# A change to a kernel

A Trainium2 kernel in Tile for eight cores. Each change is traced through the code before it is run; then its result is given, and at the end why.

## The inputs

From the reference program:

~~~python
kernel_name = 'mk_macaron_d1_jaxref_r8_19b785'
_drawn_inputs = setup_float32
def setup_float32(seed: int=0):
    np.random.seed(seed)
    _w = jnp.asarray
    def _L0_attn_setup():
        import jax, jax.numpy as jnp
        from jax import lax
        import numpy as np
        D_MODEL, D_INNER, D_STATE, D_CONV, DT_RANK = (128, 256, 16, 4, 64)
        B, L = (2, 128)
        key = jax.random.key(0)
        ks = jax.random.split(key, 10)
        s = lambda *sh: 1.0 / np.sqrt(sh[0])
        return {'x': jax.random.normal(ks[0], (B, L, D_MODEL), jnp.float32), 'W_in': jax.random.normal(ks[1], (D_MODEL, 2 * D_INNER), jnp.float32) * s(D_MODEL), 'conv_w': jax.random.normal(ks[2], (D_INNER, D_CONV), jnp.float32) * s(D_CONV), 'conv_b': jax.random.normal(ks[3], (D_INNER,), jnp.float32) * 0.1, 'W_x': jax.random.normal(ks[4], (D_INNER, DT_RANK + 2 * D_STATE), jnp.float32) * s(D_INNER), 'W_dt': jax.random.normal(ks[5], (DT_RANK, D_INNER), jnp.float32) * s(DT_RANK), 'b_dt': jax.random.uniform(ks[6], (D_INNER,), jnp.float32, -4.0, -2.0), 'A_log': jnp.log(jnp.broadcast_to(jnp.arange(1, D_STATE + 1, dtype=jnp.float32), (D_INNER, D_STATE))), 'D_param': jnp.ones((D_INNER,), jnp.float32), 'W_out': jax.random.normal(ks[7], (D_INNER, D_MODEL), jnp.float32) * s(D_INNER)}
    _L0_attn_in = _L0_attn_setup()
    def _L0_ffn_setup():
        import jax, jax.numpy as jnp
        import numpy as np
        B, S, H = (2, 128, 128)
        E, F = (8, 512)
        GATE_TEMP = 0.1
        key = jax.random.key(0)
        ks = jax.random.split(key, 6)
        s_h = 1.0 / np.sqrt(H)
        s_f = 1.0 / np.sqrt(F)
        return {'hidden_states': jax.random.normal(ks[0], (B, S, H), dtype=jnp.float32), 'w_router': jax.random.normal(ks[1], (H, E), dtype=jnp.float32) * s_h, 'w_gating': jax.random.normal(ks[2], (H, E), dtype=jnp.float32) * s_h, 'w_gate': jax.random.normal(ks[3], (E, H, F), dtype=jnp.float32) * s_h, 'w_up': jax.random.normal(ks[4], (E, H, F), dtype=jnp.float32) * s_h, 'w_down': jax.random.normal(ks[5], (E, F, H), dtype=jnp.float32) * s_f}
    _L0_ffn_in = _L0_ffn_setup()
    _d = {'L0_attn_x': _L0_attn_in['x'], 'L0_attn_W_in': _L0_attn_in['W_in'], 'L0_attn_conv_w': _L0_attn_in['conv_w'], 'L0_attn_conv_b': _L0_attn_in['conv_b'], 'L0_attn_W_x': _L0_attn_in['W_x'], 'L0_attn_W_dt': _L0_attn_in['W_dt'], 'L0_attn_b_dt': _L0_attn_in['b_dt'], 'L0_attn_A_log': _L0_attn_in['A_log'], 'L0_attn_D_param': _L0_attn_in['D_param'], 'L0_attn_W_out': _L0_attn_in['W_out'], 'L0_ffn_w_router': _L0_ffn_in['w_router'], 'L0_ffn_w_gating': _L0_ffn_in['w_gating'], 'L0_ffn_w_gate': _L0_ffn_in['w_gate'], 'L0_ffn_w_up': _L0_ffn_in['w_up'], 'L0_ffn_w_down': _L0_ffn_in['w_down']}
    _x0 = _d['L0_attn_x']
    _d['L0_attn_x'] = jax.random.normal(jax.random.fold_in(jax.random.key(0), 1), (4, 1024, 128), dtype=_x0.dtype)
    del _x0
    return _d
def setup_float32(seed=0):
    import zlib
    import numpy as np
    out = dict(_drawn_inputs(seed))
    spreads = {'L0_attn_D_param': (1.0, 0.2)}
    factors = {}
    for name, (base, spread) in spreads.items():
        noise = np.random.default_rng([zlib.crc32(name.encode()), seed]).standard_normal(out[name].shape)
        drawn = base * np.exp(spread * noise) if base else spread * noise
        out[name] = jnp.asarray(drawn.astype(out[name].dtype))
    for name, factor in factors.items():
        out[name] = (out[name] * factor).astype(out[name].dtype)
    return out
def setup_inputs():
    return {k: jnp.asarray(v).astype(jnp.bfloat16) for k, v in setup_float32(0).items()}
~~~

## The kernel

This version passes the check below.

~~~python
import functools
import math
import concourse.bass as bass
import concourse.tile as tile
from concourse import mybir
from concourse.libnrt import (
    TRN2_NUM_CORES_PER_NODE,
    PhysicalAddress,
    get_dma_mask_from_physical,
    logical_to_physical_core_id,
)
BF = mybir.dt.bfloat16
F32 = mybir.dt.float32
AF = mybir.ActivationFunctionType
OP = mybir.AluOpType
AX = mybir.AxisListType
ET = mybir.EngineType
NODE = TRN2_NUM_CORES_PER_NODE
NE, H, F, DI, NS = 8, 128, 512, 256, 16
NCH = 2
RAW = 2
TC = 512
TO = 256
BOTH = ("core_a", "core_b")
def input_shard_spec():
    return {
        "L0_attn_x": (BOTH, None, None),
        "L0_attn_W_dt": (None, "hbm"),
        "L0_attn_b_dt": ("hbm",),
        "L0_attn_A_log": ("hbm", None),
        "L0_attn_D_param": ("hbm",),
    }
@functools.cache
def _phys(base, r, node_id_4):
    return logical_to_physical_core_id(base + r, node_id_4, trn_type="TRN2")
def _route(arm, to_rank, skip=0, count=16):
    base = arm.logical - arm.logical % 8
    dst = _phys(base, to_rank, arm.node_id_4)
    full = get_dma_mask_from_physical(int(arm) % NODE, dst)
    eng = [e for e in range(16) if full >> e & 1 and not skip >> e & 1][:count]
    assert len(eng) == count, (eng, count)
    mask = sum(1 << e for e in eng)
    return PhysicalAddress.from_phys(dst), mask
def _transfer(arm, to_rank, src, dst, sem, skip=0, count=8):
    pa, mask = _route(arm, to_rank, skip, count)
    return bass.RemoteDMATransfer(
        dma_engine_mask=mask,
        srcs=[src],
        dsts=[bass.Dst(dst, rid=pa.rid, pnc=pa.pnc, write_sem=sem.sem)],
        alu_op=bass.HOSTGEN_ALU_COPY,
    ), mask
def kernel(tc: tile.TileContext, ins: dict, outs: list) -> None:
    nc = tc.nc
    out = outs[0]
    I = {k.replace("L0_attn_", "").replace("L0_ffn_", ""): v for k, v in ins.items()}
    from contextlib import ExitStack
    with ExitStack() as es:
        P1 = es.enter_context(tc.sbuf_pool(name="const", bufs=1))
        W2 = es.enter_context(tc.sbuf_pool(name="work", bufs=2))
        W3 = es.enter_context(tc.sbuf_pool(name="work3", bufs=3))
        WA = es.enter_context(tc.sbuf_pool(name="decay", bufs=6))
        W4 = es.enter_context(tc.sbuf_pool(name="work4", bufs=4))
        WD = es.enter_context(tc.sbuf_pool(name="diags", bufs=7))
        PS = es.enter_context(tc.psum_pool(name="ps", bufs=2))
        PS1 = es.enter_context(tc.psum_pool(name="ps1", bufs=1))
        XN = [P1.tile([128, 16 + TC], BF, name=f"XN{c}") for c in range(NCH)]
        Y = [P1.tile([128, 2, TO], BF, name=f"Y{c}") for c in range(NCH)]
        G = [P1.tile([128, 8, 2 * H], BF, name=f"G{c}") for c in range(NCH)]
        for c in range(NCH):
            nc.gpsimd.memset(XN[c][:, 0:16], 0.0)
            nc.vector.memset(G[c][:].rearrange("p r f -> p (r f)").bitcast(F32), 0.0)
        cc = es.enter_context(
            tc.collective(
                replica_groups=[list(range(8))],
                shared_outs=[*(t[:] for t in XN), *(t[:] for t in Y), *(t[:] for t in G)],
                sems=3 * NCH,
            )
        )
        sem_x, sem_y, sem_g = cc.sems[0:NCH], cc.sems[NCH:2 * NCH], cc.sems[2 * NCH:3 * NCH]
        es.enter_context(tc.manual_schedule(engines={ET.Activation, ET.Pool, ET.PE}))
        pid = nc.sync.partition_id()
        hb = nc.sync.snap(pid % 2)
        xin = P1.tile([128, NCH, 2 * H], BF, name="xin")
        xv = I["x"][:, :, :].rearrange("b (c h p j) d -> (b h) p c (j d)", c=NCH, h=2, p=128, j=2)
        nc.sync.dma_start(out=xin[:], in_=xv[bass.ds(hb, 1), :, :, :].rearrange("h p c f -> p (h c) f"))
        wr = P1.tile([128, 2, NE], BF, name="wr")
        nc.scalar.dma_start(out=wr[:, 0, :], in_=I["w_router"][:, :])
        nc.scalar.dma_start(out=wr[:, 1, :], in_=I["w_gating"][:, :])
        wg = P1.tile([128, NE, F], BF, name="wg")
        wu = P1.tile([128, NE, F], BF, name="wu")
        wd = P1.tile([128, NE, 4, H], BF, name="wd")
        for e0, e1 in ((0, 1), (1, 2), (2, 4), (4, 8)):
            nc.sync.dma_start(out=wg[:, e0:e1, :], in_=I["w_gate"][e0:e1, :, :].rearrange("e h f -> h e f"))
            nc.sync.dma_start(out=wu[:, e0:e1, :], in_=I["w_up"][e0:e1, :, :].rearrange("e h f -> h e f"))
            nc.scalar.dma_start(
                out=wd[:, e0:e1].rearrange("p e c h -> p e (c h)"),
                in_=I["w_down"][e0:e1, :, :].rearrange("e (p c) h -> p e (c h)", c=4),
            )
        ohb = nc.sync.snap(1 - hb)
        win = P1.tile([128, 3, 128], BF, name="win")
        wiv = I["W_in"][:, :].rearrange("h (q d) -> q h d", d=128)
        cwv = I["conv_w"][:, :].rearrange("(q d) k -> q (d k)", q=2)
        cwb = P1.tile([128, 2, 128, 4], BF, name="cwb")
        cb = P1.tile([1, 2, 128], BF, name="cb")
        cbc = P1.tile([128, 2], BF, name="cbc")
        cbv = I["conv_b"][:].rearrange("(q d) -> q d", q=2)
        wx = P1.tile([128, 2, 96], BF, name="wx")
        wxv = I["W_x"][:, :].rearrange("(q d) c -> q d c", q=2)
        for i, r in ((0, hb), (1, ohb)):
            nc.sync.dma_start(out=win[:, i, :], in_=wiv[bass.ds(r, 1), :, :].rearrange("q h d -> h (q d)"))
            nc.sync.dma_start(
                out=cwb[:, i].rearrange("p d k -> p (d k)"),
                in_=cwv[bass.ds(r, 1), :].rearrange("q f -> (q f)").partition_broadcast(128),
            )
            nc.sync.dma_start(out=cb[:, i, :], in_=cbv[bass.ds(r, 1), :])
            nc.sync.dma_start(out=cbc[:, i:i + 1], in_=cbv[bass.ds(r, 1), :].rearrange("q d -> d q"))
            nc.sync.dma_start(out=wx[:, i, :], in_=wxv[bass.ds(r, 1), :, :].rearrange("q d c -> d (q c)"))
        nc.sync.dma_start(
            out=win[:, 2, :], in_=wiv[bass.ds(nc.sync.snap(hb + 2), 1), :, :].rearrange("q h d -> h (q d)")
        )
        wdt = P1.tile([64, 128], BF, name="wdt")
        nc.sync.dma_start(out=wdt[:], in_=I["W_dt"][:, :])
        bdt = P1.tile([128, 1], BF, name="bdt")
        nc.sync.dma_start(out=bdt[:], in_=I["b_dt"][:].rearrange("(d o) -> d o", o=1))
        alog = P1.tile([128, NS], BF, name="alog")
        nc.sync.dma_start(out=alog[:], in_=I["A_log"][:, :])
        dpb = P1.tile([128, 1], BF, name="dpb")
        nc.sync.dma_start(out=dpb[:], in_=I["D_param"][:].rearrange("(d o) -> d o", o=1))
        wo = P1.tile([128, 2, H], BF, name="wo")
        nc.sync.dma_start(out=wo[:], in_=I["W_out"][:, :].rearrange("(s d) h -> d s h", s=2))
        mhalf = P1.tile([128, 4], F32, name="mhalf")
        nc.gpsimd.memset(mhalf[:], -0.5)
        ident = P1.tile([128, 128], BF, name="ident")
        nc.gpsimd.memset(ident[:], 1.0)
        nc.gpsimd.affine_select(
            out=ident[:], in_=ident[:], pattern=[[1, 128]], compare_op=OP.is_equal, fill=0.0,
            base=0, channel_multiplier=-1,
        )
        base = P1.tile([128, 2, 2, NE], F32, name="base")
        nc.gpsimd.memset(base[:, :, 0], math.e)
        nc.gpsimd.memset(base[:, :, 1], math.exp(10.0))
        ones = P1.tile([1, TC], BF, name="ones")
        nc.gpsimd.memset(ones[:], 1.0)
        def diag(out, in_, n):
            nc.gpsimd.affine_select(
                out=out, in_=in_.unsqueeze(2).to_broadcast([128, n, 128]),
                pattern=[[0, n], [1, 128]], compare_op=OP.is_equal, fill=0.0, base=0, channel_multiplier=-1,
            )
        def busy(lhs, rhs, n, cols):
            for i in range(n):
                nc.tensor.matmul(warm[:, 0:cols], lhs, rhs, start=True, stop=True)
        warm = PS1.tile([128, TC], F32, name="warm", tag="py")
        busy(ident[:], ident[:].unsqueeze(1).to_broadcast([128, 2, 128]), 22, 256)
        K = {}
        def variance(X):
            st = W2.tile([128, 2, 6], F32, name="st")
            mv = W2.tile([128, 2, 2], F32, name="mv")
            for j in range(2):
                nc.vector.bn_stats(st[:, j], X[:, j])
                nc.vector.bn_aggr(mv[:, j], st[:, j])
            ve = W2.tile([128, 2], F32, name="ve")
            nc.vector.tensor_scalar(ve[:], mv[:, :, 1], 1e-5, None, op0=OP.add)
            return mv, ve
        def normalize(X, stats):
            mv, ve = stats
            rs = W2.tile([128, 2], F32, name="rs")
            nc.gpsimd.tensor_tensor(rs[:], ve[:], mhalf[:, 0:2], op=OP.pow)
            xn = W3.tile([128, 2, H], BF, name="xn")
            for j in range(2):
                nc.vector.tensor_scalar(
                    xn[:, j], X[:, j], mv[:, j, 0:1], rs[:, j:j + 1], op0=OP.subtract, op1=OP.mult
                )
            return xn
        def chain(shape, dt, name):
            if K.get("free"):
                return PS1.tile(shape, dt, name=name, tag="py")
            return PS.tile(shape, dt, name=name, tag="m")
        def transposed(xn):
            pt = chain([128, 2, 128], BF, "pt")
            for j in range(2):
                nc.tensor.transpose(pt[:, j], xn[:, j], ident[:])
            return pt
        def flip(P):
            pt = transposed(P["xn"])
            P["xT"] = W2.tile([128, 2, 128], BF, name="xT")
            nc.vector.tensor_copy(P["xT"][:], pt[:])
        def logits(P):
            xT = P["xT"]
            pl = chain([128, 2, 2, NE], F32, "pl")
            for j in range(2):
                nc.tensor.matmul(pl[:, j], xT[:, j], wr[:], start=True, stop=True)
            mx = W2.tile([128, 2, 2], F32, name="mx")
            nc.vector.tensor_reduce(mx[:], pl[:], axis=AX.X, op=OP.max)
            lg = W2.tile([128, 2, 2, NE], F32, name="lg")
            nc.vector.tensor_tensor(
                lg[:], pl[:], mx[:].unsqueeze(3).to_broadcast([128, 2, 2, NE]), op=OP.subtract
            )
            P["lg"] = lg
        def weigh(P, on_pool=False):
            lg = P["lg"]
            ex = W2.tile([128, 2, 2, NE], F32, name="ex")
            if on_pool:
                nc.gpsimd.tensor_tensor(ex[:], base[:], lg[:], op=OP.pow)
            else:
                nc.scalar.activation(ex[:, :, 0], lg[:, :, 0], AF.Exp)
                nc.scalar.activation(ex[:, :, 1], lg[:, :, 1], AF.Exp, scale=10.0)
            sm = W2.tile([128, 2, 2], F32, name="sm")
            nc.vector.tensor_reduce(sm[:], ex[:], axis=AX.X, op=OP.add)
            pp = W2.tile([128, 2, NE], F32, name="pp")
            nc.vector.tensor_tensor(pp[:], ex[:, :, 0], ex[:, :, 1], op=OP.mult)
            sp = W2.tile([128, 2], F32, name="sp")
            nc.vector.tensor_reduce(sp[:], pp[:], axis=AX.X, op=OP.add)
            ss = W2.tile([128, 2], F32, name="ss")
            nc.vector.tensor_tensor(ss[:], sm[:, :, 0], sm[:, :, 1], op=OP.mult)
            nc.vector.scalar_tensor_tensor(ss[:], ss[:], 1e-9, sp[:], op0=OP.mult, op1=OP.add)
            rc = W2.tile([128, 2], F32, name="rc")
            nc.vector.reciprocal(rc[:], ss[:])
            cw = W2.tile([128, NE, 2], F32, name="cw")
            nc.vector.scalar_tensor_tensor(
                cw[:].rearrange("p e j -> p j e"), pp[:], 0.5, rc[:].unsqueeze(2).to_broadcast([128, 2, NE]),
                op0=OP.mult, op1=OP.mult,
            )
            dc = W2.tile([128, NE - RAW, 2, 128], BF, name="dc")
            for ep in range(RAW // 2, NE // 2):
                diag(
                    dc[:, 2 * ep - RAW:2 * ep + 2 - RAW].rearrange("p e j t -> p (e j) t"),
                    cw[:, 2 * ep:2 * ep + 2].rearrange("p e j -> p (e j)"), 4,
                )
            P["xe"] = W2.tile([128, NE - RAW, TO], BF, name="xe")
            P.update(dc=dc, cw=cw)
        def scale(P, ep):
            pb = PS.tile([128, 2, 2, 128], F32, name="pb", tag="m")
            for k in range(2):
                for j in range(2):
                    nc.tensor.matmul(pb[:, k, j], P["xn"][:, j], P["dc"][:, 2 * ep + k - RAW, j], start=True, stop=True)
            P["pb", ep] = pb
        def scaled(P, ep):
            nc.scalar.copy(
                P["xe"][:, 2 * ep - RAW:2 * ep + 2 - RAW, :], P["pb", ep][:].rearrange("p k j t -> p k (j t)")
            )
        def ffn(P, X, hooks):
            xf = P["xT"][:].rearrange("p j t -> p (j t)")
            P["X"] = X
            hidden = {}
            def down(i):
                e, cp = divmod(i, 2)
                if i == 0:
                    P["both"] = PS1.tile([128, 2, 2, H], F32, name="acc")
                    P["acc"] = P["both"][:, 0]
                    P["raw", 0] = P["both"][:, 1]
                if e == 1 and cp == 0:
                    P["raw", 1] = PS.tile([128, 2, H], F32, name="raw", tag="m")[:]
                to, first, last = (P["raw", e], e, e) if e < RAW else (P["acc"], RAW, NE - 1)
                for k in range(2):
                    c = 2 * cp + k
                    for j in range(2):
                        nc.tensor.matmul(
                            to[:, j], hidden[i][:, k, j * 128:(j + 1) * 128], wd[:, e, c, :],
                            start=(e == first and c == 0 and j == 0), stop=(e == last and c == 3 and j == 1),
                        )
            for i in range(2 * NE):
                e, cp = divmod(i, 2)
                for f in hooks.get(i, ()):
                    f()
                g = PS.tile([128, 2, TO], F32, name="g")
                u = PS.tile([128, 2, TO], F32, name="u")
                for k in range(2):
                    wsl = slice(2 * cp + k, F, 4)
                    nc.tensor.matmul(g[:, k], wg[:, e, wsl], xf, start=True, stop=True)
                for k in range(2):
                    wsl = slice(2 * cp + k, F, 4)
                    nc.tensor.matmul(
                        u[:, k], wu[:, e, wsl], xf if e < RAW else P["xe"][:, e - RAW, :], start=True, stop=True
                    )
                sg = W4.tile([128, 2, TO], BF, name="sg")
                nc.scalar.activation(sg[:], g[:], AF.Silu)
                hh = W4.tile([128, 2, TO], BF, name="hh")
                nc.vector.tensor_tensor(hh[:], u[:], sg[:], op=OP.mult)
                hidden[i] = hh
                if i >= 2:
                    down(i - 2)
                yield
            for i in (2 * NE - 2, 2 * NE - 1):
                down(i)
                yield
        def fold(P, e):
            R = W2.tile([128, 2, H], F32, name="XR")
            for j in range(2):
                nc.vector.scalar_tensor_tensor(
                    R[:, j], P["raw", e][:, j], P["cw"][:, e, j:j + 1], P["X"][:, j], op0=OP.mult, op1=OP.add
                )
            P["X"] = R[:]
        def back(P, R):
            nc.vector.tensor_tensor(R[:], P["acc"], P["X"], op=OP.add)
        def send_x(c, xn2):
            pt = transposed(xn2)
            xs = W2.tile([128, TO], BF, name="xs")
            nc.vector.tensor_copy(xs[:].rearrange("h (p j) -> h j p", j=2), pt[:])
            for arm in tc.SwitchCoreId([ET.Pool]):
                r = arm.logical % 8
                at = 16 + (r % 2) * TO
                t1, m1 = _transfer(arm, r, xs[:], XN[c][:, at:at + TO], sem_x[c])
                t2, m2 = _transfer(arm, r ^ 1, xs[:], XN[c][:, at:at + TO], sem_x[c], skip=m1)
                cc.remote_dma_fused([t1, t2])
        def mamba_setup():
            Aneg = P1.tile([128, NS], F32, name="Aneg")
            af = P1.tile([128, NS], F32, name="af")
            nc.gpsimd.tensor_copy(af[:], alog[:])
            nc.gpsimd.tensor_tensor(Aneg[:], base[:, 0, 0, 0:1].to_broadcast([128, NS]), af[:], op=OP.pow)
            nc.gpsimd.tensor_scalar(Aneg[:], Aneg[:], -1.0, None, op0=OP.mult)
            cbf = P1.tile([128, 2], F32, name="cbf")
            nc.gpsimd.tensor_copy(cbf[:], cbc[:])
            bdtf = P1.tile([128, 1], F32, name="bdtf")
            nc.gpsimd.tensor_copy(bdtf[:], bdt[:])
            diagD = P1.tile([128, 128], BF, name="diagD")
            nc.gpsimd.tensor_tensor(diagD[:], ident[:], dpb[:, 0:1].to_broadcast([128, 128]), op=OP.mult)
            wh = P1.tile([128, 3, 128], BF, name="wh")
            nc.gpsimd.tensor_scalar(wh[:], win[:], 0.5, None, op0=OP.mult)
            cbh = P1.tile([1, 2, 128], BF, name="cbh")
            nc.gpsimd.tensor_scalar(cbh[:], cb[:], 0.5, None, op0=OP.mult)
            wk = P1.tile([128, 2, 4, 128], BF, name="wk")
            for i in range(2):
                for k in range(4):
                    nc.gpsimd.tensor_tensor(wk[:, i, k, :], wh[:, i, :], cwb[:, i, :, k], op=OP.mult)
            K.update(Aneg=Aneg, bdtf=bdtf, diagD=diagD, wh=wh, cbh=cbh, cbf=cbf, wk=wk)
        def dt_weights():
            pw = PS.tile([64, 2, 128], BF, name="pw", tag="m")
            for i in range(2):
                nc.tensor.transpose(pw[:, i], wx[:, i, 0:64], ident[:])
            wxT = P1.tile([64, 2, 128], BF, name="wxT")
            nc.vector.tensor_copy(wxT[:], pw[:])
            pv = PS.tile([128, 2, 128], F32, name="pv", tag="m")
            for i in range(2):
                nc.tensor.matmul(pv[:, i], wxT[:, i], wdt[:], start=True, stop=True)
            wc = P1.tile([128, 2, 128], BF, name="wc")
            nc.vector.tensor_copy(wc[:], pv[:])
            K.update(wc=wc)
        def silu2(out, p, by_tanh, bias=0.0):
            if by_tanh:
                th = W2.tile([128, TC], BF, name="th")
                nc.scalar.activation(th[:], p[:], AF.Tanh)
                nc.vector.scalar_tensor_tensor(out, th[:], 1.0, p[:], op0=OP.add, op1=OP.mult)
            else:
                nc.scalar.activation(out, p[:], AF.Silu, scale=2.0, bias=bias)
        def prefix(c, S):
            xc = P1.tile([128, 2, TC], BF, name=f"xc{c}")
            sz = P1.tile([128, TC], BF, name=f"sz{c}")
            bc = P1.tile([128, 32, 4], BF, name=f"bc{c}")
            S.update(xc=xc, sz=sz, bc=bc, dg={})
            T = {}
            def arrive():
                cc.wait_inc(sem_x[c], 16, acquire=[XN[c][:, 16:16 + TC]])
                if c + 1 < NCH:
                    nc.gpsimd.tensor_copy(XN[c + 1][:, 13:16], XN[c][:, 16 + TC - 3:16 + TC])
            def conv(i, k0, k1):
                if k0 == 0:
                    T[i] = PS.tile([128, TC], F32, name="pc", tag="m")
                    if c:
                        nc.tensor.matmul(T[i][:], K["cbh"][:, i], ones[:], start=True, stop=False)
                for k in range(k0, k1):
                    nc.tensor.matmul(
                        T[i][:], K["wk"][:, i, k, :], XN[c][:, 13 + k:13 + k + TC],
                        start=(c == 0 and k == 0), stop=(k == 3),
                    )
            def act(i):
                silu2(xc[:, i], T[i], c > 0, 0.0 if c else K["cbf"][:, i:i + 1])
            def z():
                T[2] = PS.tile([128, TC], F32, name="pz", tag="m")
                nc.tensor.matmul(T[2][:], K["wh"][:, 2], XN[c][:, 16:16 + TC], start=True, stop=True)
            def actz():
                silu2(sz[:], T[2], c > 0)
            def project_bc():
                pbc = PS.tile([128, 4, 32], F32, name="pbc", tag="m")
                for j in range(4):
                    for i in range(2):
                        nc.tensor.matmul(
                            pbc[:, j], xc[:, i, j * 128:(j + 1) * 128], wx[:, i, 64:96], start=(i == 0), stop=(i == 1)
                        )
                nc.vector.tensor_copy(bc[:].rearrange("p n j -> p j n"), pbc[:])
            def project_dt():
                S["pdt"] = PS.tile([128, TC], F32, name="pdt", tag="m")
                for i in range(2):
                    nc.tensor.matmul(S["pdt"][:], K["wc"][:, i], xc[:, i], start=(i == 0), stop=(i == 1))
            return {
                "arrive": arrive, "a": lambda: conv(0, 0, 2), "b": lambda: conv(0, 2, 4), "z": z, "actz": actz,
                "c": lambda: conv(1, 0, 2), "d": lambda: conv(1, 2, 4), "act0": lambda: act(0), "act1": lambda: act(1),
                "bc": project_bc, "dt": project_dt,
            }
        def bcdiag(S, k):
            dg = WD.tile([128, 2, 2, 4, 128], BF, name="dg")
            for w in range(2):
                diag(
                    dg[:, w].rearrange("p n j t -> p (n j) t"),
                    S["bc"][:, 16 * w + 2 * k:16 * w + 2 * k + 2, :].rearrange("p n j -> p (n j)"), 8,
                )
            S["dg"][k] = dg
        def steps(c, S):
            dt = P1.tile([128, TC], F32, name=f"dt{c}")
            nc.scalar.activation(dt[:], S["pdt"][:], AF.Softplus, bias=K["bdtf"][:, 0:1])
            dtx = W2.tile([128, TC], BF, name="dtx")
            nc.vector.tensor_tensor(dtx[:], dt[:], S["xc"][:, 0], op=OP.mult)
            S.update(dt=dt, dtx=dtx, dA={})
        def flip_dtx(c, S):
            ptx = PS.tile([128, 4, 128], BF, name="ptx", tag="m")
            for j in range(4):
                nc.tensor.transpose(ptx[:, j], S["dtx"][:, j * 128:(j + 1) * 128], ident[:])
            dtxT = P1.tile([128, 4, 128], BF, name=f"dtxT{c}")
            nc.vector.tensor_copy(dtxT[:], ptx[:])
            S["dtxT"] = dtxT
        def decay(S, n):
            dA = WA.tile([128, TC], F32, name="dA")
            nc.scalar.activation(dA[:], S["dt"][:], AF.Exp, scale=K["Aneg"][:, n:n + 1])
            S["dA"][n] = dA
        LEAD = 4
        def inputs(S, n):
            pb = PS.tile([128, 4, 128], F32, name="pB", tag="g")
            for j in range(4):
                nc.tensor.matmul(pb[:, j], S["dtxT"][:, j], S["dg"][n // 2][:, 0, n % 2, j], start=True, stop=True)
            S["pB", n] = pb
        def outputs(S, n):
            for j in range(4):
                nc.tensor.matmul(
                    S["py"][:, j * 128:(j + 1) * 128], S["hT", n][:, j], S["dg"][n // 2][:, 1, n % 2, j], start=False,
                    stop=(n == NS - 1 and j == 3),
                )
        def skip(S):
            S["py"] = PS1.tile([128, TC], F32, name="py")
            nc.tensor.matmul(S["py"][:], K["diagD"][:], S["xc"][:, 0], start=True, stop=False)
        def scans(c, S, prev, hooks):
            S["h"] = {}
            inputs(S, 0)
            if c == 0:
                skip(S)
            for n in range(NS):
                if n + 1 < NS:
                    inputs(S, n + 1)
                for f in hooks.get(n, ()):
                    f()
                if c + 1 < NCH:
                    hc = P1.tile([128, TC], BF, name=f"h{c}_{n}")
                else:
                    hc = W3.tile([128, TC], BF, name="hc")
                S["h"][n] = hc
                nc.vector.tensor_tensor_scan(
                    out=hc[:], data0=S["dA"].pop(n)[:], data1=S.pop(("pB", n))[:].rearrange("p j t -> p (j t)"),
                    initial=0.0 if prev is None else prev["h"][n][:, TC - 1:TC], op0=OP.mult, op1=OP.add,
                )
                ph = PS.tile([128, 4, 128], BF, name="ph", tag="u")
                for j in range(4):
                    nc.tensor.transpose(ph[:, j], hc[:, j * 128:(j + 1) * 128], ident[:])
                if n + LEAD < NS:
                    decay(S, n + LEAD)
                hT = W4.tile([128, 4, 128], BF, name="hT")
                nc.scalar.copy(hT[:], ph[:])
                S["hT", n] = hT
                if n == 1 and prev is not None:
                    skip(S)
                    outputs(S, 0)
                elif n > 1 or (n == 1 and prev is None):
                    outputs(S, n - 1)
        def send_y(c, S):
            yg = W2.tile([128, TC], BF, name="yg")
            nc.vector.tensor_tensor(yg[:], S["py"][:], S["sz"][:], op=OP.mult)
            for arm in tc.SwitchCoreId([ET.Pool]):
                r = arm.logical % 8
                hbs = r % 2
                t1, m1 = _transfer(arm, r, yg[:, hbs * TO:(hbs + 1) * TO], Y[c][:, hbs], sem_y[c])
                t2, m2 = _transfer(arm, r ^ 1, yg[:, (1 - hbs) * TO:(2 - hbs) * TO], Y[c][:, hbs], sem_y[c], skip=m1)
                cc.remote_dma_fused([t1, t2])
        X2 = [P1.tile([128, 2, H], F32, name=f"X2_{c}") for c in range(NCH)]
        def project(c, X1):
            cc.wait_inc(sem_y[c], 16, acquire=[Y[c][:]])
            po = chain([128, 2, H], F32, "po")
            for j in range(2):
                for s in range(2):
                    nc.tensor.matmul(po[:, j], Y[c][:, s, j:TO:2], wo[:, s], start=(s == 0), stop=(s == 1))
            nc.vector.tensor_tensor(X2[c][:], po[:], X1[:], op=OP.add)
        ov = out[:, :, :].rearrange("b (c h p j) d -> c h p b (j d)", c=NCH, h=2, p=128, j=2)
        def send_out(c, P):
            X3 = P1.tile([128, 2, H], BF, name=f"X3_{c}")
            back(P, X3)
            for arm in tc.SwitchCoreId([ET.Pool]):
                r = arm.logical % 8
                t1, _ = _transfer(arm, 0, X3[:].rearrange("p j d -> p (j d)"), G[c][:, r], sem_g[c], count=8)
                cc.remote_dma_fused([t1])
        def store(c):
            for arm in tc.SwitchCoreId([ET.Pool]):
                if arm.logical % 8 == 0:
                    cc.wait_inc(sem_g[c], 8 * 8, acquire=[G[c][:]])
            gv = G[c][:].rearrange("p (b h) f -> h p b f", h=2)
            nc.sync.dma_start(out=ov[c, 0], in_=gv[0])
            (nc.scalar if c == NCH - 1 else nc.sync).dma_start(out=ov[c, 1], in_=gv[1])
        xin4 = xin[:].rearrange("p c (j d) -> p c j d", j=2)
        X1 = [P1.tile([128, 2, H], F32, name=f"X1_{c}") for c in range(NCH)]
        S = [{}, {}]
        def at(f, *args):
            return functools.partial(f, *args)
        def run(gen, n=18):
            for _ in range(n):
                next(gen, None)
        def silu_table(i):
            nc.scalar.activation(dummy[:, i:i + 1], mhalf[:, 0:1], AF.Silu)
        dummy = P1.tile([128, 2], F32, name="dummy")
        P = [{}, {}, {}, {}]
        V = [variance(xin4[:, c]) for c in range(NCH)]
        for c in range(NCH):
            P[c]["xn"] = normalize(xin4[:, c], V[c])
        for c in range(NCH):
            flip(P[c])
            logits(P[c])
        weigh(P[0])
        weigh(P[1])
        silu_table(0)
        f1a = ffn(P[0], xin4[:, 0], {
            2: [at(scale, P[0], 1)], 3: [at(scaled, P[0], 1)], 4: [at(scale, P[0], 2), at(fold, P[0], 0)],
            5: [at(scaled, P[0], 2)], 6: [at(scale, P[0], 3), at(fold, P[0], 1)], 7: [at(scaled, P[0], 3), mamba_setup],
            9: [at(scale, P[1], 1)], 10: [at(scaled, P[1], 1), dt_weights], 11: [at(scale, P[1], 2)],
            12: [at(scaled, P[1], 2)], 13: [at(scale, P[1], 3)], 14: [at(scaled, P[1], 3)],
        })
        run(f1a, 2)
        busy(ident[:], P[0]["xT"][:].rearrange("p j t -> p (j t)"), 12, 256)
        run(f1a, 14)
        pre = prefix(0, S[0])
        N = {}
        def residual(c):
            back(P[c], X1[c])
            N["v", c] = variance(X1[c])
        def norm2(c):
            N[c] = normalize(X1[c], N["v", c])
        f1b = ffn(P[1], xin4[:, 1], {
            2: [at(residual, 0)], 3: [at(norm2, 0)], 4: [at(fold, P[1], 0)],
            5: [lambda: send_x(0, N[0])], 6: [at(fold, P[1], 1)],
            8: [pre["arrive"], pre["a"]], 9: [pre["b"], pre["c"]], 10: [pre["d"], pre["act0"]], 11: [pre["act1"], pre["z"]],
            12: [pre["actz"], pre["bc"]], 13: [at(bcdiag, S[0], 0)], 14: [at(bcdiag, S[0], 1), pre["dt"]],
            15: [at(bcdiag, S[0], 2)],
        })
        run(f1b, 1)
        run(f1a, 1)
        run(f1b, 1)
        run(f1a, 1)
        run(f1b, 14)
        steps(0, S[0])
        run(f1b, 2)
        flip_dtx(0, S[0])
        residual(1)
        bcdiag(S[0], 3)
        for n in range(LEAD):
            decay(S[0], n)
        norm2(1)
        bcdiag(S[0], 4)
        pre = prefix(1, S[1])
        scans(0, S[0], None, {
            3: [lambda: send_x(1, N[1]), at(bcdiag, S[0], 5)], 4: [at(bcdiag, S[0], 6)],
            5: [at(bcdiag, S[0], 7), pre["arrive"]], 6: [pre["a"]], 7: [pre["b"]], 8: [pre["act0"], pre["c"]],
            9: [pre["d"]], 10: [pre["act1"], pre["z"]], 11: [pre["actz"], pre["bc"]],
            12: [pre["dt"], at(bcdiag, S[1], 0)], 13: [at(steps, 1, S[1]), at(bcdiag, S[1], 1)],
            14: [at(decay, S[1], 0), at(bcdiag, S[1], 2)], 15: [at(decay, S[1], 1), at(flip_dtx, 1, S[1])],
        })
        decay(S[1], 2)
        decay(S[1], 3)
        def f2_residual(c):
            project(c, X1[c])
            N["f", c] = variance(X2[c])
        def f2_norm(c):
            P[2 + c]["xn"] = normalize(X2[c][:], N["f", c])
        scans(1, S[1], S[0], {
            0: [at(bcdiag, S[1], 3)], 1: [at(outputs, S[0], NS - 1), at(send_y, 0, S[0]), at(bcdiag, S[1], 4)],
            4: [at(bcdiag, S[1], 5), at(f2_residual, 0)], 5: [at(f2_norm, 0)], 6: [at(bcdiag, S[1], 6)],
            8: [at(flip, P[2]), at(bcdiag, S[1], 7)], 10: [at(logits, P[2])],
            13: [at(weigh, P[2]), at(silu_table, 1)],
        })
        K["free"] = True
        f2a = ffn(P[2], X2[0][:], {
            1: [at(outputs, S[1], NS - 1), at(send_y, 1, S[1])],
            3: [at(scale, P[2], 1)], 4: [at(scaled, P[2], 1), at(scale, P[2], 2), at(fold, P[2], 0)],
            5: [at(scaled, P[2], 2), at(f2_residual, 1)], 6: [at(scale, P[2], 3), at(fold, P[2], 1)],
            7: [at(scaled, P[2], 3), at(f2_norm, 1)], 10: [at(flip, P[3])], 12: [at(logits, P[3])], 14: [at(weigh, P[3])],
        })
        run(f2a, 16)
        def early(c):
            send_out(c, P[2 + c])
        f2b = ffn(P[3], X2[1][:], {
            2: [at(early, 0)], 3: [at(scale, P[3], 1)],
            4: [at(scaled, P[3], 1), at(scale, P[3], 2), at(fold, P[3], 0)],
            5: [at(scaled, P[3], 2)], 6: [at(scale, P[3], 3), at(fold, P[3], 1)], 7: [at(scaled, P[3], 3)],
            9: [at(store, 0)],
        })
        run(f2b, 1)
        run(f2a, 1)
        run(f2b, 1)
        run(f2a, 1)
        run(f2b)
        send_out(1, P[3])
        store(1)
~~~

## The check

Each version is built for the chip and then run in the instruction-level simulator with its race detector on. The run must end, and the outputs must be finite and agree with the reference within bounds. A version can fail by a data race, a semaphore race, a deadlock, NaN or inf, wrong values, a read of memory that it has not written, or a refusal by the build. The simulator fills memory that was never written with NaN and refuses most reads of bytes that still belong to an earlier tile. Tile gives a tile its slot at its first write; tiles of one tag take their slots in the order in which the code first writes them, while other ready work may be reordered; a deadlock over slots is found when the kernel is built.

## Change 1, to the kernel above

~~~diff
--- before.py
+++ after.py
@@ -161,10 +161,12 @@
             ve = W2.tile([128, 2], F32, name="ve")
             nc.vector.tensor_scalar(ve[:], mv[:, :, 1], 1e-5, None, op0=OP.add)
             return mv, ve
-        def normalize(X, stats):
-            mv, ve = stats
+        def rstd(V):
             rs = W2.tile([128, 2], F32, name="rs")
-            nc.gpsimd.tensor_tensor(rs[:], ve[:], mhalf[:, 0:2], op=OP.pow)
+            nc.gpsimd.tensor_tensor(rs[:], V[1][:], mhalf[:, 0:2], op=OP.pow)
+            return V[0], rs
+        def normalize(X, V):
+            mv, rs = V
             xn = W3.tile([128, 2, H], BF, name="xn")
             for j in range(2):
                 nc.vector.tensor_scalar(
@@ -181,14 +183,18 @@
                 nc.tensor.transpose(pt[:, j], xn[:, j], ident[:])
             return pt
         def flip(P):
-            pt = transposed(P["xn"])
+            P["pt"] = transposed(P["xn"])
+        def flipped(P):
             P["xT"] = W2.tile([128, 2, 128], BF, name="xT")
-            nc.vector.tensor_copy(P["xT"][:], pt[:])
+            nc.vector.tensor_copy(P["xT"][:], P["pt"][:])
         def logits(P):
             xT = P["xT"]
             pl = chain([128, 2, 2, NE], F32, "pl")
             for j in range(2):
                 nc.tensor.matmul(pl[:, j], xT[:, j], wr[:], start=True, stop=True)
+            P["pl"] = pl
+        def exponents(P):
+            pl = P["pl"]
             mx = W2.tile([128, 2, 2], F32, name="mx")
             nc.vector.tensor_reduce(mx[:], pl[:], axis=AX.X, op=OP.max)
             lg = W2.tile([128, 2, 2, NE], F32, name="lg")
@@ -196,14 +202,16 @@
                 lg[:], pl[:], mx[:].unsqueeze(3).to_broadcast([128, 2, 2, NE]), op=OP.subtract
             )
             P["lg"] = lg
-        def weigh(P, on_pool=False):
+        def exps(P, on_pool=False):
             lg = P["lg"]
-            ex = W2.tile([128, 2, 2, NE], F32, name="ex")
+            P["ex"] = ex = W2.tile([128, 2, 2, NE], F32, name="ex")
             if on_pool:
                 nc.gpsimd.tensor_tensor(ex[:], base[:], lg[:], op=OP.pow)
             else:
                 nc.scalar.activation(ex[:, :, 0], lg[:, :, 0], AF.Exp)
                 nc.scalar.activation(ex[:, :, 1], lg[:, :, 1], AF.Exp, scale=10.0)
+        def weigh(P):
+            ex = P["ex"]
             sm = W2.tile([128, 2, 2], F32, name="sm")
             nc.vector.tensor_reduce(sm[:], ex[:], axis=AX.X, op=OP.add)
             pp = W2.tile([128, 2, NE], F32, name="pp")
@@ -327,8 +335,10 @@
             pw = PS.tile([64, 2, 128], BF, name="pw", tag="m")
             for i in range(2):
                 nc.tensor.transpose(pw[:, i], wx[:, i, 0:64], ident[:])
-            wxT = P1.tile([64, 2, 128], BF, name="wxT")
-            nc.vector.tensor_copy(wxT[:], pw[:])
+            K["wxT"] = P1.tile([64, 2, 128], BF, name="wxT")
+            nc.vector.tensor_copy(K["wxT"][:], pw[:])
+        def dt_weights2():
+            wxT = K["wxT"]
             pv = PS.tile([128, 2, 128], F32, name="pv", tag="m")
             for i in range(2):
                 nc.tensor.matmul(pv[:, i], wxT[:, i], wdt[:], start=True, stop=True)
@@ -423,44 +433,45 @@
                     S["py"][:, j * 128:(j + 1) * 128], S["hT", n][:, j], S["dg"][n // 2][:, 1, n % 2, j], start=False,
                     stop=(n == NS - 1 and j == 3),
                 )
-        def skip(S):
-            S["py"] = PS1.tile([128, TC], F32, name="py")
+        def skip(c, S):
+            S["py"] = PS1.tile([128, TC], F32, name="py", tag="py" if c else "acc")
             nc.tensor.matmul(S["py"][:], K["diagD"][:], S["xc"][:, 0], start=True, stop=False)
-        def scans(c, S, prev, hooks):
-            S["h"] = {}
-            inputs(S, 0)
-            if c == 0:
-                skip(S)
-            for n in range(NS):
-                if n + 1 < NS:
-                    inputs(S, n + 1)
-                for f in hooks.get(n, ()):
+        def scans(hooks):
+            inputs(S[0], 0)
+            skip(0, S[0])
+            for m in range(NCH * NS):
+                c, n = divmod(m, NS)
+                if n == 0:
+                    S[c]["h"] = {}
+                for f in hooks.get(m, ()):
                     f()
+                if m + 1 < NCH * NS:
+                    inputs(S[(m + 1) // NS], (m + 1) % NS)
                 if c + 1 < NCH:
                     hc = P1.tile([128, TC], BF, name=f"h{c}_{n}")
                 else:
                     hc = W3.tile([128, TC], BF, name="hc")
-                S["h"][n] = hc
+                S[c]["h"][n] = hc
                 nc.vector.tensor_tensor_scan(
-                    out=hc[:], data0=S["dA"].pop(n)[:], data1=S.pop(("pB", n))[:].rearrange("p j t -> p (j t)"),
-                    initial=0.0 if prev is None else prev["h"][n][:, TC - 1:TC], op0=OP.mult, op1=OP.add,
+                    out=hc[:], data0=S[c]["dA"].pop(n)[:],
+                    data1=S[c].pop(("pB", n))[:].rearrange("p j t -> p (j t)"),
+                    initial=S[c - 1]["h"][n][:, TC - 1:TC] if c else 0.0, op0=OP.mult, op1=OP.add,
                 )
                 ph = PS.tile([128, 4, 128], BF, name="ph", tag="u")
                 for j in range(4):
                     nc.tensor.transpose(ph[:, j], hc[:, j * 128:(j + 1) * 128], ident[:])
                 if n + LEAD < NS:
-                    decay(S, n + LEAD)
+                    decay(S[c], n + LEAD)
                 hT = W4.tile([128, 4, 128], BF, name="hT")
                 nc.scalar.copy(hT[:], ph[:])
-                S["hT", n] = hT
-                if n == 1 and prev is not None:
-                    skip(S)
-                    outputs(S, 0)
-                elif n > 1 or (n == 1 and prev is None):
-                    outputs(S, n - 1)
+                S[c]["hT", n] = hT
+                if m >= 2:
+                    outputs(S[(m - 2) // NS], (m - 2) % NS)
+        def gate_y(S):
+            S["yg"] = W2.tile([128, TC], BF, name="yg")
+            nc.vector.tensor_tensor(S["yg"][:], S["py"][:], S["sz"][:], op=OP.mult)
         def send_y(c, S):
-            yg = W2.tile([128, TC], BF, name="yg")
-            nc.vector.tensor_tensor(yg[:], S["py"][:], S["sz"][:], op=OP.mult)
+            yg = S["yg"]
             for arm in tc.SwitchCoreId([ET.Pool]):
                 r = arm.logical % 8
                 hbs = r % 2
@@ -503,19 +514,23 @@
         dummy = P1.tile([128, 2], F32, name="dummy")
         P = [{}, {}, {}, {}]
         V = [variance(xin4[:, c]) for c in range(NCH)]
+        V = [rstd(v) for v in V]
         for c in range(NCH):
             P[c]["xn"] = normalize(xin4[:, c], V[c])
         for c in range(NCH):
             flip(P[c])
+            flipped(P[c])
             logits(P[c])
-        weigh(P[0])
-        weigh(P[1])
+            exponents(P[c])
+        for c in range(NCH):
+            exps(P[c])
+            weigh(P[c])
         silu_table(0)
         f1a = ffn(P[0], xin4[:, 0], {
             2: [at(scale, P[0], 1)], 3: [at(scaled, P[0], 1)], 4: [at(scale, P[0], 2), at(fold, P[0], 0)],
             5: [at(scaled, P[0], 2)], 6: [at(scale, P[0], 3), at(fold, P[0], 1)], 7: [at(scaled, P[0], 3), mamba_setup],
             9: [at(scale, P[1], 1)], 10: [at(scaled, P[1], 1), dt_weights], 11: [at(scale, P[1], 2)],
-            12: [at(scaled, P[1], 2)], 13: [at(scale, P[1], 3)], 14: [at(scaled, P[1], 3)],
+            12: [at(scaled, P[1], 2), dt_weights2], 13: [at(scale, P[1], 3)], 14: [at(scaled, P[1], 3)],
         })
         run(f1a, 2)
         busy(ident[:], P[0]["xT"][:].rearrange("p j t -> p (j t)"), 12, 256)
@@ -526,7 +541,7 @@
             back(P[c], X1[c])
             N["v", c] = variance(X1[c])
         def norm2(c):
-            N[c] = normalize(X1[c], N["v", c])
+            N[c] = normalize(X1[c], rstd(N["v", c]))
         f1b = ffn(P[1], xin4[:, 1], {
             2: [at(residual, 0)], 3: [at(norm2, 0)], 4: [at(fold, P[1], 0)],
             5: [lambda: send_x(0, N[0])], 6: [at(fold, P[1], 1)],
@@ -549,40 +564,41 @@
         norm2(1)
         bcdiag(S[0], 4)
         pre = prefix(1, S[1])
-        scans(0, S[0], None, {
-            3: [lambda: send_x(1, N[1]), at(bcdiag, S[0], 5)], 4: [at(bcdiag, S[0], 6)],
-            5: [at(bcdiag, S[0], 7), pre["arrive"]], 6: [pre["a"]], 7: [pre["b"]], 8: [pre["act0"], pre["c"]],
-            9: [pre["d"]], 10: [pre["act1"], pre["z"]], 11: [pre["actz"], pre["bc"]],
-            12: [pre["dt"], at(bcdiag, S[1], 0)], 13: [at(steps, 1, S[1]), at(bcdiag, S[1], 1)],
-            14: [at(decay, S[1], 0), at(bcdiag, S[1], 2)], 15: [at(decay, S[1], 1), at(flip_dtx, 1, S[1])],
-        })
-        decay(S[1], 2)
-        decay(S[1], 3)
         def f2_residual(c):
             project(c, X1[c])
             N["f", c] = variance(X2[c])
+        def f2_rstd(c):
+            N["f", c] = rstd(N["f", c])
         def f2_norm(c):
             P[2 + c]["xn"] = normalize(X2[c][:], N["f", c])
-        scans(1, S[1], S[0], {
-            0: [at(bcdiag, S[1], 3)], 1: [at(outputs, S[0], NS - 1), at(send_y, 0, S[0]), at(bcdiag, S[1], 4)],
-            4: [at(bcdiag, S[1], 5), at(f2_residual, 0)], 5: [at(f2_norm, 0)], 6: [at(bcdiag, S[1], 6)],
-            8: [at(flip, P[2]), at(bcdiag, S[1], 7)], 10: [at(logits, P[2])],
-            13: [at(weigh, P[2]), at(silu_table, 1)],
+        scans({
+            3: [lambda: send_x(1, N[1]), at(bcdiag, S[0], 5)], 4: [at(bcdiag, S[0], 6)],
+            5: [at(bcdiag, S[0], 7), pre["arrive"], pre["a"]], 6: [pre["b"]], 7: [pre["act0"], pre["c"]],
+            8: [pre["d"]], 9: [pre["act1"], pre["z"]], 10: [pre["actz"]], 11: [pre["bc"], at(bcdiag, S[1], 0)],
+            12: [pre["dt"], at(steps, 1, S[1]), at(bcdiag, S[1], 1)],
+            13: [at(decay, S[1], 0)], 14: [at(decay, S[1], 1), at(bcdiag, S[1], 2)],
+            15: [at(flip_dtx, 1, S[1]), at(decay, S[1], 2), at(decay, S[1], 3)],
+            16: [at(skip, 1, S[1]), at(bcdiag, S[1], 3)], 18: [at(gate_y, S[0]), at(send_y, 0, S[0]), at(bcdiag, S[1], 4)],
+            20: [at(bcdiag, S[1], 5)], 21: [at(f2_residual, 0)], 22: [at(f2_rstd, 0), at(f2_norm, 0), at(bcdiag, S[1], 6)],
+            24: [at(flip, P[2]), at(flipped, P[2]), at(bcdiag, S[1], 7)], 25: [at(logits, P[2]), at(exponents, P[2])],
+            28: [at(exps, P[2]), at(weigh, P[2]), at(silu_table, 1)],
         })
         K["free"] = True
+        es.enter_context(tc.manual_schedule(engines={ET.DVE}))
+        def early(c):
+            send_out(c, P[2 + c])
         f2a = ffn(P[2], X2[0][:], {
-            1: [at(outputs, S[1], NS - 1), at(send_y, 1, S[1])],
+            1: [at(outputs, S[1], NS - 2)], 2: [at(outputs, S[1], NS - 1), at(gate_y, S[1]), at(send_y, 1, S[1])],
             3: [at(scale, P[2], 1)], 4: [at(scaled, P[2], 1), at(scale, P[2], 2), at(fold, P[2], 0)],
-            5: [at(scaled, P[2], 2), at(f2_residual, 1)], 6: [at(scale, P[2], 3), at(fold, P[2], 1)],
-            7: [at(scaled, P[2], 3), at(f2_norm, 1)], 10: [at(flip, P[3])], 12: [at(logits, P[3])], 14: [at(weigh, P[3])],
+            5: [at(scaled, P[2], 2), at(f2_residual, 1)], 6: [at(scale, P[2], 3), at(fold, P[2], 1), at(f2_rstd, 1)],
+            7: [at(scaled, P[2], 3), at(f2_norm, 1)], 8: [at(flip, P[3])], 9: [at(flipped, P[3])],
+            10: [at(logits, P[3])], 11: [at(exponents, P[3]), at(exps, P[3], True)],
         })
         run(f2a, 16)
-        def early(c):
-            send_out(c, P[2 + c])
         f2b = ffn(P[3], X2[1][:], {
-            2: [at(early, 0)], 3: [at(scale, P[3], 1)],
-            4: [at(scaled, P[3], 1), at(scale, P[3], 2), at(fold, P[3], 0)],
-            5: [at(scaled, P[3], 2)], 6: [at(scale, P[3], 3), at(fold, P[3], 1)], 7: [at(scaled, P[3], 3)],
+            2: [at(early, 0), at(weigh, P[3])], 3: [at(scale, P[3], 1)],
+            4: [at(scaled, P[3], 1), at(fold, P[3], 0)], 5: [at(scale, P[3], 2)],
+            6: [at(scaled, P[3], 2), at(fold, P[3], 1)], 7: [at(scale, P[3], 3)], 8: [at(scaled, P[3], 3)],
             9: [at(store, 0)],
         })
         run(f2b, 1)
~~~

### Trace

1. Hunks in order.
 - `rstd` split from `normalize`: tags `rs`, `ve`, `mv`, same shapes.
 - `flip`/`flipped`, `logits`/`exponents`, `exps`/`weigh`: split at PSUM `pt`, PSUM `pl` and SBUF `ex`.
 - `dt_weights` split: `pw` then `pv`, tag `m`, `wxT` kept in `K`.
 - `skip(c, S)`: chunk 0's `py` moves to tag `acc`.
 - `scans`: one loop of 32 trips, hooks before `inputs`, `outputs` lagging by two.
 - `gate_y` split from `send_y`.
 - Hook tables: renumbered.
 - `manual_schedule` for DVE entered after the scans.
 - f2a/f2b tables: `exps(P[3], True)` on Pool, `weigh(P[3])` in f2b.

2. Names of the splits. `V = [rstd(v) for v in V]` makes pairs (`mv`, `rs`), which `mv, rs = V` unpacks. `norm2` wraps `rstd(N["v", c])`. `f2_rstd` rewrites `N["f", c]` before `f2_norm`: hook 22 lists them in that order, and f2a has them at 6 and 7. `rstd` reads `V[1]`, which is `ve`. At the start two `mv`, `ve` and `rs` tiles are live against two buffers, so they fit.

3. Initial tag `m`, two slots. The order is pt0, pl0, pt1, pl1. pt1 takes pt0's slot after `flipped(P[0])`, and pl1 takes pl0's after `exponents(P[0])`. Both reads precede in program order.

4. `dt_weights2` at f1a hook 12. The tag order is pb(9), pw(10), pb(11), pv(12), pb(13). pv takes pw's slot, read by the copy at 10. The pb of 13 takes the slot of 11's pb, read by `scaled` at 12. `K["wxT"]` is set at 10, and `wc` is first read by `project_dt` in f1b.

5. PSUM banks: tags m, g, u at two each, plus `py` and `acc`, make 8. Is `acc` the same tag as ffn's `name="acc"`? The default tag is the name, as the existing pair `name="g"` and `tag="g"` also assumes. Both tiles are 2048 bytes. Chunk 0's `py` in `acc` follows `residual(1)`, which reads `P[1]["acc"]` before the scans. The next `acc` is in f2a at i=2, in `down(0)`, while `gate_y(S[0])` is at m=18. Chunk 1's `py` at m=16 follows `warm`, last written by the 12-matmul `busy`.

6. Accumulation. The Trainium skill's PSUM page states that a start matmul clears a whole bank's bits on the quadrants it writes. Could another start land in either `py` bank mid-group? In the scans `chain` uses tag `m`, because `K["free"]` is set only afterwards. In f2a the first `chain` is `po` at hook 5, after `gate_y(S[1])` at 2. Each `skip` writes all 512 columns with `start=True`, so later `start=False` writes add.

7. Trips of the merged loop.
 - m=0: inputs(S0,1) and scan 0. m=1: no outputs. m=2: outputs(S0,0).
 - m=15: hooks run `flip_dtx(1)`, then `inputs(S[1], 0)` reads `dtxT` and dg0, made at 11.
 - m=16: `skip(1)`; scan uses `S[0]["h"][0]`; outputs(S0,14). m=17: outputs(S0,15), stop set.
 - m=18: `gate_y(S[0])`, then outputs(S1,0), after its `skip`.
 - m=31: no inputs; outputs(S1,13). f2a hook 1 gives 14, hook 2 gives 15 and then `gate_y(S[1])`.
 Every n is added once for each chunk.

8. Small rings in the loop. hT: written at m, read at m+2, so three live against four. ph: two slots, read the same trip. pB: `inputs` for m+1 takes the slot of m-1, whose scan came earlier. hc of chunk 1 is read by its own trip's transposes, three slots.

9. dg ring, 7 slots. Does any `bcdiag` need a slot that a later `outputs` frees?
 - S0 dg7 at m=5 needs dg0's last reader, outputs(1) at m=3.
 - S1 dg0 at 11 needs S0 dg1, outputs(3) at 5. S1 dg1 at 12 needs m=7; dg2 at 14 needs m=9.
 - dg3 at 16 needs 11; dg4 at 18 needs 13; dg5 at 20 needs 15; dg6 at 22 needs 17.
 - dg7 at 24 needs S1 dg0, outputs(S1,1) at 19.
 Every release comes earlier. Production is in time too: inputs(S1,2k) runs at m=15+2k, so dg3 is needed at 21 (made 16) and dg7 at 29 (made 24).

10. dA ring, 6 slots. S0's last decay is at m=11. S1's decay 0 at 13 takes the slot of S0's 10, scanned at 10; decay 3 at 15 takes that of S0's 13, scanned at 13. `steps` at 12 creates `S["dA"]` and `dt` before them. S1's decay 4 at m=16 takes S0's 14.

11. Tag `m` in the loop. Order: pt(3), pc0(5), pc1(7), pz(9), pbc(11), pdt(12), ptx(15), po(21), pt(24), pl(25). pz takes pc0's slot (act0 at 7); pbc takes pc1's (act1 at 9); pdt takes pz's (actz at 10); ptx takes pbc's (copied at 11); po takes pdt's (Softplus at 12). Conv finishes k=3 at 6 and 8, ahead of its activations. `xc` halves precede `bc` and `dt`.

12. Cross-core waits. `arrive` waits 16 on `sem_x[1]` at m=5; all cores send at m=3, and two transfers of 8 engines arrive. Its neighbour on Pool, `bcdiag(S[0],7)`, depends on PE at m=3, before PE can stall in `a`. `sem_y[0]` is waited at 21, sent at 18. `sem_y[1]` is waited at f2a 5, sent at 2. No wait precedes its send.

13. f2a `py` tag: po(5) read at 5, pt(8) read by `flipped` at 9, pl(10) read by `exponents` at 11. Reads precede each next first write. `exps(P[3], True)` has SBUF F32 operands `base`, `lg`, `ex`, legal for Pool. `base` holds e at index 0 and e^10 at index 1 of the router/gating axis, matching `exp(lg)` and `exp(10*lg)`. `lg` is at most 0, so nothing overflows.

14. f2b: `early(0)` at 2 reads P[2]'s acc before `down(0)` opens the new one; f2a's last down ran before. `weigh(P[3])` at 2 precedes `scale` at 3 and `fold` at 4. xe: e=2 read at i=4 (scaled at 4), e=4 at i=8 (6), e=6 at i=12 (8). Tag m: pb1(3), raw1(4), pb2(5), pb3(7). pb2 follows scaled 1; pb3 at 7 comes after `scaled` 2 and `fold` 1, both at 6. raw1 completes in `down(3)` at i=5.

15. DVE in program order from f2a on. Could that close a cycle with ACT, Pool and PE, also ordered? Steps 13 and 14 show, for the slots they trace, the release ahead of its reuse in code order, and the producer ahead of its consumer, so those edges point forward. How a second `manual_schedule` context combines with the first is not printed; no fault can be drawn from it.

16. Weighing: no fault found on any printed line. The riskiest new access is chunk 0's `py` in the `acc` bank, closed by `residual(1)` before the scans and `gate_y(S[0])` at 18 before `down(0)`. The forecast is a pass, with remaining doubt on the nested scheduling context.

Verdict before the run: it passes the check (chance of passing: 87 in 100).

### Result

The version passed the check.

## Why change 1 passed

A near version read memory that it had not written, or went out of bounds:

~~~text
concourse.bass_interp.WorkerFailure: Worker process crashed during simulation: 1 (exit code 1), 2 (exit code 1), 5 (exit code 1), 6 (exit code 1)
Worker 1 raised RuntimeError: Attempt to read data for sbuf tensor xe_4646 (id: 363) accessed memory that's potentially conflicting with
- xe_310 (line 237, id: 69)
(The other workers' errors are in this exception's `raised`, and on stderr.)
~~~

From that version to this one:

~~~diff
--- before.py
+++ after.py
@@ -597,7 +597,7 @@
         run(f2a, 16)
         f2b = ffn(P[3], X2[1][:], {
-            2: [at(early, 0)], 3: [at(weigh, P[3])],
-            4: [at(scale, P[3], 1), at(fold, P[3], 0)], 5: [at(scaled, P[3], 1), at(scale, P[3], 2)],
-            6: [at(scaled, P[3], 2), at(scale, P[3], 3), at(fold, P[3], 1)], 7: [at(scaled, P[3], 3)],
+            2: [at(early, 0), at(weigh, P[3])], 3: [at(scale, P[3], 1)],
+            4: [at(scaled, P[3], 1), at(fold, P[3], 0)], 5: [at(scale, P[3], 2)],
+            6: [at(scaled, P[3], 2), at(fold, P[3], 1)], 7: [at(scale, P[3], 3)], 8: [at(scaled, P[3], 3)],
             9: [at(store, 0)],
         })
~~~

The easiest place to break is f2b's first scaled expert. `ffn` runs the hooks of trip i, then the u matmul reads `P["xe"][:, e - RAW, :]` from e=2, that is from i=4. `scaled(P, 1)` is what writes xe indices 0 and 1. This version has `4: [at(scaled, P[3], 1), at(fold, P[3], 0)]`, so the write is issued before that trip's read. To allow it, `weigh`, which creates `dc` and `xe`, moves to hook 2 and `scale` to hook 3. The later pairs are in time too: e=4 is read at i=8 and scaled at 6, e=6 is read at i=12 and scaled at 8.

The near version had `weigh` at 3, `scale` at 4 and `scaled(P[3], 1)` at 5, so trip 4 read xe before its first write. The message says a read of `xe_4646` hit memory conflicting with `xe_310`. These are likely P[3]'s tile and an earlier block's, since four xe tiles share the two `W2` slots; the message does not name the blocks.

The rule comes from the check's description and the message: Tile gives a slot at the first write, and most reads of bytes still belonging to an earlier tile are refused, this matmul's read of `xe` among them. The simulator pass settles nothing about the chip: not run there.

The trace in hindsight. The forecast was right. Step 14 decided it: "e=2 read at i=4 (scaled at 4), e=4 at i=8 (6), e=6 at i=12 (8)" is the order that the near version broke at its first entry. Recounted and correct: the seven-slot `dg` ring of step 9, the six-slot `dA` ring of step 10 and the tag m order of step 11. Step 15 left open how the second `manual_schedule`, for DVE, combines with the first; the pass settles that the build accepts it and that no deadlock was found.

To carry over. When hooks that fill a tile are moved to other trips of an interleaved loop, check for each slice that the filling hook stands at or before the trip whose matmul first reads it, counting that hooks run ahead of that trip's matmuls.
